# A change to a kernel

A Trainium2 kernel in raw Bass. Each change is traced through the code before it is run; then its result is given, and at the end why.

## The inputs

From the reference program:

~~~python
kernel_name = 'mk_adj_resnorm_d4_adj_r2_0249e4'
~~~

The reference program's inputs, by name, type and shape:

~~~text
x: float32 [8, 1024, 128]
adj: float32 [1024, 1024]
L0_gnn_weight: float32 [128, 128]
L0_gnn_bias: float32 [128]
L1_gnn_q: float32 [128, 128]
L1_gnn_k: float32 [128, 128]
L1_gnn_v: float32 [128, 128]
L2_gnn_g_w: float32 [257]
L2_gnn_g_b: float32 []
L2_gnn_weight: float32 [128, 128]
L2_gnn_bias: float32 [128]
L3_gnn_weight: float32 [3, 1, 128, 128]
L3_gnn_bias: float32 [1, 1, 128]
~~~

## The kernel

This version passes the check below. Parts that the changes do not touch are left out, as marked.

~~~python
import concourse.bass as bass
from concourse import mybir
from contextlib import ExitStack
import numpy as np
F32 = mybir.dt.float32
F16 = mybir.dt.float16
U32 = mybir.dt.uint32
ALU = mybir.AluOpType
ACT = mybir.ActivationFunctionType
AX = mybir.AxisListType
B, N, D = 8, 1024, 128
P = 128
C = N // P
HALF = 512
EPS = 1e-5
NORM_FLOOR = 1e-12
MIN_MAX = 1e-30
POW2_MASK = 0x7F800000
X_UP = 16.0
SUM_UP = 4096.0
SJ_UP = 1024.0
W_DOWN = 1.0 / 32
Q_DOWN = 1.0 / 4
ADJ_UP = 256.0
LAP_UP = 64.0
LO_UP = 2048.0
P_UP = 16.0
Y0_DOWN = 1.0 / 1024
Y2_DOWN = 1.0 / 1024
TANH_CAP = 8.0
ROOT, ARG, SHIFT = 5, 6, 7
LN_ARG = 5
LN_LINKS = 6
END = 4
L2_LINKS = 4
WEIGHTS_AT = 3
V_CHUNKS = 4
AVW = 130
RING = 4
AHEAD = 3
class Count:
    def __init__(self, eng, sem, b, per):
        self.eng, self.sem, self.base, self.per, self.n = eng, sem, b * per, per, 0
    def mark(self, ins):
        ins.then_inc(self.sem, 1)
        self.n += 1
    def wait(self):
        self.eng.wait_ge(self.sem, self.base + self.n)
    def link(self, ins):
        self.mark(ins)
        self.wait()
    def end(self):
        assert self.n == self.per, (self.n, self.per)
class Stage:
    def __init__(self, x3, xq, gr, pq, u, outb, acc):
        self.x3, self.xq, self.gr, self.pq, self.u, self.outb, self.acc = x3, xq, gr, pq, u, outb, acc
def adj_resnorm(nc, x, adj, w0, b0, q, k, v, gw, gb, w2, b2, w3, b3, out):
    ctx = ExitStack()
    with ctx:
        def sb(name, shape, dt=F32):
            return ctx.enter_context(nc.sbuf_tensor(name, shape, dt))
        def ps(name, shape):
            return ctx.enter_context(nc.psum_tensor(name, shape, F32))
        def sem(name):
            return ctx.enter_context(nc.semaphore(name))
# ... lines 66 to 81 left out
        c_w0, c_tanh, c_v, c_l2, c_u, c_o = (coef[:, j:j + 1] for j in range(6))
# ... lines 83 to 89 left out
        gr = sb("gr", [P, 2, N], F16)
# ... lines 91 to 95 left out
        x2 = sb("x2", [P, C, D])
# ... lines 97 to 107 left out
        xq = sb("xq", [P, 2, N], F16)
        pq = sb("pq", [P, C, D])
        u = sb("u", [P, C, D])
        outb = sb("outb", [P, C, D])
# ... lines 112 to 114 left out
        small = sb("small", [P, 5, 8, C])
# ... lines 116 to 120 left out
        r0 = ps("r0", [P, N])
        r1 = ps("r1", [P, N])
        av = ps("av", [P, 3, HALF])
        m7 = ps("m7", [P, HALF])
        r2 = av[:].rearrange("p a n -> p (a n)")[:, 0:N]
        def cd(ap):
            return ap.rearrange("p (c d) -> p c d", c=C)
        z_all = Stage(x3, xq, gr, pq, u, outb, r0)
        z_end = Stage(cd(att[:, 0]), x1T, p_hi[:, 0:2], cd(att[:, 1]), cd(att[:, 2]), cd(att[:, 3]), r1)
# ... lines 130 to 137 left out
        S = {n_: sem(n_) for n_ in names}
        adj_in = [sem(f"adj_in{c}") for c in range(C)]
        block = ctx.enter_context(nc.Block())
        def half(h):
            return slice(h * HALF, (h + 1) * HALF)
        def chunk(c):
            return slice(c * P, (c + 1) * P)
        def half_chunks(h):
            return slice(h * C // 2, (h + 1) * C // 2)
        def is_first(i, n):
            return isinstance(i, int) and i == n
        def iterations(eng, body):
            body(-1, True, False, False, False)
            body(0, True, True, False, False)
            body(1, True, True, True, False)
            body(2, True, True, True, True)
            with eng.Fori(3, B - 1) as i:
                body(i, True, True, True, True)
            body(B - 1, False, True, True, True)
        x_v = x.rearrange("b (c p) d -> b p c d", p=P)
        @block.sync
        def _(sp):
            sp.dma_start(x0[:], x_v[0]).then_inc(S["x_in"], 16)
            adj_v = adj.rearrange("(c p) m -> c p m", p=P)
            for c in range(C):
                sp.dma_start(adj_rows[:, c, :], adj_v[c]).then_inc(adj_in[c], 16)
                if c == 1:
                    for dst, src in ((b0_bc[:], b0), (b2_bc[:], b2), (b3_bc[:], b3.rearrange("a b d -> (a b d)")),
                                     (wj_bc[:], gw[0:D]), (wi_bc[:], gw[D:2 * D]),
                                     (wr_gb[:, 0:1], gw[2 * D:2 * D + 1]), (wr_gb[:, 1:2], gb)):
                        sp.dma_start(dst, src.partition_broadcast(P)).then_inc(S["w_in"], 16)
            out_v = out.rearrange("b (c p) d -> b p c d", p=P)
            def body(i, nxt, cur, prev, last):
                if nxt and cur:
                    sp.wait_ge(S["e0"], i + 1)
                    sp.dma_start(x0[:], x_v[i + 1]).then_inc(S["x_in"], 16)
                if last:
                    sp.wait_ge(S["ln3_a"], i - 1)
                    sp.dma_start(out_v[i - 2], outb[:]).then_inc(S["stored"], 16)
            iterations(sp, body)
            sp.wait_ge(S["ln3_a"], B - 1)
            sp.dma_start(out_v[B - 2], outb[:]).then_inc(S["stored"], 16)
            for h in range(2):
                sp.wait_ge(S["ln3_v"], h + 1)
                sp.wait_ge(S["ln3_a"], B + h)
                sp.dma_start(out_v[B - 1][:, half_chunks(h)], z_end.outb[:, half_chunks(h)]).then_inc(S["stored"], 16)
            sp.wait_ge(S["stored"], 16 * (B + 1))
        @block.gpsimd
        def _(pool):
            nc.gpsimd.memset(ident[:], 0.0).then_inc(S["ident_ok"], 1)
            pool.wait_ge(S["ident_ok"], 1)
            nc.gpsimd.affine_select(out=ident[:], in_=ident[:], compare_op=ALU.not_equal, fill=1.0, base=0,
                                    pattern=[[-1, P]], channel_multiplier=1).then_inc(S["ident_ok"], 1)
            nc.gpsimd.memset(minus_half[:], -0.5).then_inc(S["ident_ok"], 1)
            pool.wait_ge(S["ident_ok"], 3)
            def inverse_root(dst, src):
                return nc.gpsimd.tensor_tensor(dst, src, minus_half[:], ALU.pow)
            def norm_root(k_, b):
                pool.wait_ge(S[f"ln{k_}"], LN_LINKS * b + LN_ARG)
                inverse_root(small[:, k_, ROOT], small[:, k_, ARG]).then_inc(S[f"ln{k_}_r"], 1)
            def body(i, nxt, cur, prev, last):
                if is_first(i, B - 1):
                    return
                if prev:
                    norm_root(2, i - 1)
                if last:
                    norm_root(3, i - 2)
                if is_first(i, 0):
                    norm_root(1, i)
                if is_first(i, -1):
                    pool.wait_ge(S["deg_ok"], C)
                    inverse_root(dis[:], deg[:]).then_inc(S["dis_ok"], 1)
                if nxt:
                    pool.wait_ge(S["e0_c"], 8 * (i + 2))
                    inverse_root(small[:, 4, ROOT], small[:, 4, ARG]).then_inc(S["norm_r"], 1)
                if nxt:
                    norm_root(0, i + 1)
                if prev and cur:
                    norm_root(1, i)
            iterations(pool, body)
            norm_root(2, B - 2)
            norm_root(3, B - 3)
            norm_root(1, B - 1)
            norm_root(2, B - 1)
            norm_root(3, B - 2)
            for h in range(2):
                hc = half_chunks(h)
                pool.wait_ge(S["ln3"], LN_LINKS * (B - 1 + h) + LN_ARG)
                nc.gpsimd.tensor_tensor(small[:, END, ROOT, hc], small[:, END, ARG, hc], minus_half[:, hc],
                                        ALU.pow).then_inc(S["ln3_r"], 1)
        @block.scalar
        def _(act):
            for dst, src in ((q_sb, q), (k_sb, k)):
                act.dma_start(dst, src).then_inc(S["wq_in"], 16)
            for dst, src in ((w0_sb, w0), (v_sb, v), (w2_sb[:], w2)):
                act.dma_start(dst, src).then_inc(S["w_in"], 16)
            act.dma_start(w3_sb, w3.rearrange("k o c d -> c (k o) d")).then_inc(S["w_in"], 16)
            def copy(dst, src, scale=1.0, **more):
                return nc.scalar.activation(dst, src, ACT.Copy, scale=scale, **more)
            def x0_hi(b):
                act.wait_ge(S["x_st"], 5 * (b + 1))
                copy(x0s[:, 0], x0[:], xinv[:]).then_inc(S["x_hi"], 1)
            x0_hi(0)
            for c in range(C):
# ... lines 242 to 244 left out
                copy(adjT[:, :, chunk(c)], src, LO_UP * P_UP).then_inc(S["adj_cp"], 1)
            def degrees(first, last_):
                for c in range(first, last_):
                    copy(junk[:, c * N:(c + 1) * N], adj_rows[:, c, :], accum_out=deg[:, c:c + 1]).then_inc(S["deg_ok"], 1)
            def lap_hi_part(*rows):
                for c in rows:
                    act.wait_ge(S["lap_st"], 2 * (c + 1))
                    copy(lap[:, 0, c, :], (lap_f, lap_g)[c % 2]).then_inc(S["lap_hi"], 1)
            def norm(k_, b, t, first):
                act.wait_ge(S[f"ln{k_}"], LN_LINKS * (b + 1))
                for j in range(first, C):
                    l_ = nc.scalar.activation(t[:, j], t[:, j], ACT.Identity, scale=small[:, k_, ROOT, j:j + 1],
                                              bias=small[:, k_, SHIFT, j:j + 1])
                l_.then_inc(S[f"ln{k_}_a"], 1)
            def copy_x2(b):
                act.wait_ge(S["ln1_v"], b + 1)
                act.wait_ge(S["ln1_a"], b + 1)
                if not is_first(b, 0):
                    act.wait_ge(S["y2_mm"], 2 * b)
                copy(x2s[:, 0], x2[:], X_UP).then_inc(S["x2_hi"], 1)
            def y2_hi(b, h):
                act.wait_ge(S["y2_mm"], 2 * b + h + 1)
                copy(yT[:, 0, half(h)], m7[:], Y2_DOWN).then_inc(S["y2_hi"], 1)
            def x3t_hi(z, b, h):
                act.wait_ge(S["x3t_mm"], 2 * b + h + 1)
                copy(z.xq[:, 0, half(h)], z.acc[:, half(h)], X_UP).then_inc(S["x3t_hi"], 1)
            def r_hi(z, b, h):
                act.wait_ge(S["r_mm"], 2 * b + h + 1)
                copy(z.gr[:, 0, half(h)], r2[:, half(h)], W_DOWN).then_inc(S["r_hi"], 1)
            def p_copy(z, b):
                act.wait_ge(S["p_mm"], b + 1)
                copy(z.pq[:], cd(z.acc[:]), W_DOWN * Q_DOWN).then_inc(S["p_cp"], 1)
            def q_hi(z, b, h):
                act.wait_ge(S["q_ok"], 2 * b + h + 1)
                if h == 0:
                    act.wait_ge(S["u_mm"], b + 1)
                copy(cd(z.xq[:, 0])[:, half_chunks(h)], z.pq[:, half_chunks(h)]).then_inc(S["q_hi"], 1)
            def body(i, nxt, cur, prev, last):
                t8 = i * C
                def y2_half(h):
                    if h == 0:
                        act.wait_ge(S["p0_mm"], 2 * (i + 1))
                    y2_hi(i - 1, h)
                def y0_half(h):
                    act.wait_ge(S["y0_mm"], 2 * (i + 1) + h + 1)
                    if prev and h == 0:
                        act.wait_ge(S["p2_mm"], i)
                    copy(yT[:, 0, half(h)], r1[:, half(h)], Y0_DOWN).then_inc(S["y0_hi"], 1)
                def p_hi_part(t):
                    act.wait_ge(S["pm"], t8 + t + 1)
                    if not (is_first(i, 0) and t < RING):
                        act.wait_ge(S["av_mm"], t8 + t - RING + 1)
                    s = t % RING
                    copy(p_hi[:, s], att[:, s], 1.0 / LO_UP).then_inc(S["ph"], 1)
                if cur:
                    for t in range(C):
                        s = t % RING
                        act.wait_ge(S["s_mm"], t8 + t + 1)
                        if not (is_first(i, 0) and t < RING):
                            act.wait_ge(S["pl"], t8 + t - RING + 1)
                        nc.scalar.activation(att[:, s], (r1, r0)[t % 2][:], ACT.Tanh, scale=c_tanh).then_inc(S["th"], 1)
                        act.wait_ge(S["th"], t8 + t + 1)
                        nc.scalar.activation(att[:, s], att[:, s], ACT.Exp, scale=TANH_CAP).then_inc(S["ex"], 1)
# ... lines 308 to 338 left out
                if prev:
                    if last:
                        act.wait_ge(S["o_mm"], i - 1)
                    for h in range(2):
                        x3t_hi(z_all, i - 1, h)
# ... lines 344 to 354 left out
                if nxt:
                    norm(0, i + 1, x1, V_CHUNKS)
                    for h in range(2):
                        act.wait_ge(S["x1t_mm"], 2 * (i + 1) + h + 1)
                        copy(x1T[:, 0, half(h)], r1[:, half(h)], X_UP).then_inc(S["x1t_hi"], 1)
                if is_first(i, -1):
                    lap_hi_part(0)
# ... lines 362 to 365 left out
                if nxt:
                    for h in range(2):
                        act.wait_ge(S["g_mm"], 2 * (i + 1) + h + 1)
                        if prev and h == 0:
                            act.wait_ge(S["t_mm"], 2 * i)
                        copy(gr[:, 0, half(h)], r2[:, half(h)], W_DOWN).then_inc(S["g_hi"], 1)
                    if is_first(i, -1):
                        lap_hi_part(1)
                    for h in range(2):
                        act.wait_ge(S["v_mm"], 2 * (i + 1) + h + 1)
                        if cur and h == 0:
                            act.wait_ge(S["av_mm"], C * (i + 1))
                        copy(vhi[:, half_chunks(h), 0:D], cd(r1[:])[:, half_chunks(h)], W_DOWN).then_inc(S["v_hi"], 1)
                    act.wait_ge(S["v_hi"], 2 * (i + 2))
                    copy(vhs[:, :, 0:D], vhi[:, :, 0:D], 1.0 / LO_UP).then_inc(S["v_s"], 1)
                if prev and cur:
                    copy_x2(i)
            iterations(act, body)
            y2_hi(B - 2, 1)
            norm(2, B - 2, x3, V_CHUNKS)
            act.wait_ge(S["o_mm"], B - 2)
            for h in range(2):
                x3t_hi(z_all, B - 2, h)
            for h in range(2):
                r_hi(z_all, B - 2, h)
            act.wait_ge(S["q_lo"], 2 * (B - 2))
            p_copy(z_all, B - 2)
            norm(1, B - 1, x2, V_CHUNKS)
            copy_x2(B - 1)
            norm(3, B - 3, outb, 0)
            act.wait_ge(S["p2_mm"], B - 1)
            for h in range(2):
                y2_hi(B - 1, h)
            q_hi(z_all, B - 2, 0)
            norm(2, B - 1, z_end.x3, V_CHUNKS)
            for h in range(2):
                x3t_hi(z_end, B - 1, h)
            q_hi(z_all, B - 2, 1)
            for h in range(2):
                r_hi(z_end, B - 1, h)
            p_copy(z_end, B - 1)
            for h in range(2):
                q_hi(z_end, B - 1, h)
            norm(3, B - 2, outb, 0)
            for h in range(2):
                act.wait_ge(S["ln3"], LN_LINKS * (B + h))
                for j in range(h * C // 2 + 2, (h + 1) * C // 2):
                    l_ = nc.scalar.activation(z_end.outb[:, j], z_end.outb[:, j], ACT.Identity,
                                              scale=small[:, END, ROOT, j:j + 1], bias=small[:, END, SHIFT, j:j + 1])
                l_.then_inc(S["ln3_a"], 1)
        @block.vector
        def _(dve):
            tt = nc.vector.tensor_tensor
            ts = nc.vector.tensor_scalar
            stt = nc.vector.scalar_tensor_tensor
            def row(ap, n=C):
                return ap.unsqueeze(1).to_broadcast([P, n, D])
            def chunk_stats(k_, src, chunks=range(C)):
                for j in chunks:
                    l_ = nc.vector.bn_stats(stats[:, k_, j].rearrange("p a k -> p (a k)"), src[:, j])
                return l_
            def ln_stats(k_, b, src):
                chunk_stats(k_, src).then_inc(S[f"ln{k_}"], 1)
            def ln_arg(k_, b, cs=slice(0, C), at=None):
                ch = Count(dve, S[f"ln{k_}"], b, LN_ARG)
                ch.base, ch.n = LN_LINKS * b, 1
                ch.wait()
                at = k_ if at is None else at
                st, sm = stats[:, at, cs], small[:, at, :, cs]
                me, mo = st[:, :, 0, 1], st[:, :, 1, 1]
                tt(sm[:, 0], me, mo, ALU.add)
                tt(sm[:, 1], me, mo, ALU.subtract)
                ch.link(tt(sm[:, 2], st[:, :, 0, 2], st[:, :, 1, 2], ALU.add))
                tt(sm[:, 3], sm[:, 1], sm[:, 1], ALU.mult)
                ch.link(ts(sm[:, 4], sm[:, 0], -0.5, None, ALU.mult))
                ch.link(stt(sm[:, 0], sm[:, 3], D / 4.0, sm[:, 2], ALU.mult, ALU.add))
                ch.mark(ts(sm[:, ARG], sm[:, 0], 1.0 / D, EPS, ALU.mult, ALU.add))
                ch.end()
            def ln_begin(k_, b, src):
                ln_stats(k_, b, src)
                ln_arg(k_, b)
            def ln_shift(k_, b, cs=slice(0, C), at=None):
                dve.wait_ge(S[f"ln{k_}_r"], b + 1)
                sm = small[:, k_ if at is None else at, :, cs]
                tt(sm[:, SHIFT], sm[:, 4], sm[:, ROOT], ALU.mult).then_inc(S[f"ln{k_}"], 1)
            def ln_norm(k_, b, t):
                dve.wait_ge(S[f"ln{k_}"], LN_LINKS * (b + 1))
                sm = small[:, k_]
                for j in range(V_CHUNKS):
                    l_ = ts(t[:, j], t[:, j], sm[:, ROOT, j:j + 1], sm[:, SHIFT, j:j + 1], ALU.mult, ALU.add)
                l_.then_inc(S[f"ln{k_}_v"], 1)
            nc.vector.memset(ones[:], 1.0)
            nc.vector.memset(one_sj[:, :, 0:1], 1.0)
            nc.vector.memset(vhi[:, :, D:D + 1], 1.0)
            nc.vector.memset(vhs[:, :, D:D + 1], 1.0 / LO_UP).then_inc(S["const_ok"], 1)
            def x0_max(b):
                dve.wait_ge(S["x_in"], 16 * (b + 1))
                nc.vector.tensor_reduce(xmax[:], x0[:].rearrange("p c d -> p (c d)"), AX.X, ALU.max,
                                        apply_absolute_value=True).then_inc(S["x_max"], 1)
            def x0_scale_read(b):
                dve.wait_ge(S["x_sum"], b + 1)
                ts(xpow[:], m7[:, 4:5], MIN_MAX, None, ALU.max).then_inc(S["x_st"], 1)
            def x0_scales(b):
                ch = Count(dve, S["x_st"], b, 5)
                ch.n = 1
                ch.wait()
                ch.link(ts(xpow[:].bitcast(U32), xpow[:].bitcast(U32), POW2_MASK, None, ALU.bitwise_and))
                ch.link(nc.vector.reciprocal(xinv[:], xpow[:]))
                ch.mark(ts(c_y0[:], xpow[:], 1.0 / SUM_UP, None, ALU.mult))
                ch.mark(ts(xinv[:], xinv[:], SUM_UP, None, ALU.mult))
                ch.end()
            def x0_lo(b):
                dve.wait_ge(S["x_hi"], b + 1)
                stt(x0s[:, 1], x0[:], xinv[:], x0s[:, 0], ALU.mult, ALU.subtract).then_inc(S["x_lo"], 1)
            x0_max(0)
            dve.wait_ge(S["qk_t"], 1)
# ... lines 482 to 488 left out
            def weights_max():
                dve.wait_ge(S["w_in"], 16 * 11)
                tt(w3c[:, 2], w3_sb[:, 0], w3_sb[:, 2], ALU.subtract)
                nc.vector.tensor_copy(w3c[:, 0], w3_sb[:, 2])
                nc.vector.tensor_copy(w3c[:, 1], w3_sb[:, 1]).then_inc(S["m_cp"], 1)
                dve.wait_ge(S["m_cp"], 2)
                for j, w in enumerate((w0_sb, m_sb, v_sb, w2_sb[:], w3c.rearrange("p k d -> p (k d)"))):
                    nc.vector.tensor_reduce(wmax[:, j:j + 1], w, AX.X, ALU.max,
                                            apply_absolute_value=True).then_inc(S["w_max"], 1)
# ... lines 498 to 540 left out
            def lap_row(*rows):
                for c in rows:
                    f = (lap_f, lap_g)[c % 2]
                    if c >= 2:
                        dve.wait_ge(S["lap_lo"], c - 1)
                    stt(f, adjT[:, c, :], dis[:, c:c + 1], dis_bc, ALU.mult, ALU.mult).then_inc(S["lap_st"], 1)
                    dve.wait_ge(S["lap_st"], 2 * c + 1)
                    stt(f[:, chunk(c)], ident[:], LAP_UP, f[:, chunk(c)], ALU.mult, ALU.add).then_inc(S["lap_st"], 1)
            def lap_lo_part(*rows):
                for c in rows:
                    dve.wait_ge(S["lap_hi"], c + 1)
                    tt(lap[:, 1, c, :], (lap_f, lap_g)[c % 2], lap[:, 0, c, :], ALU.subtract).then_inc(S["lap_lo"], 1)
            def split_lo(dst, src, scale, hi, name, count):
                dve.wait_ge(S[name + "_hi"], count)
                stt(dst, src, scale, hi, ALU.mult, ALU.subtract).then_inc(S[name + "_lo"], 1)
            def y2_lo(b, h):
                split_lo(yT[:, 1, half(h)], m7[:], Y2_DOWN, yT[:, 0, half(h)], "y2", 2 * b + h + 1)
            def sums_read(b, src):
                dve.wait_ge(S["xx_mm"], b + 1)
                nc.vector.tensor_copy(xs[:, 0:3], src[:, 0:3]).then_inc(S["xb_c"], 1)
            def sums(b):
                ch = Count(dve, S["xb_c"], b, 2)
                ch.n = 1
                ch.wait()
                ts(xb[:, 0], xs[:, 0:1].to_broadcast([P, P]), 1.0 / X_UP, None, ALU.mult)
                ch.link(tt(xs[:, 3:4], xs[:, 1:2], xs[:, 2:3], ALU.add))
                ch.end()
                ts(xb[:, 1], xs[:, 3:4].to_broadcast([P, P]), wjp[:, 3:4], None, ALU.mult).then_inc(S["xb_ok"], 1)
            def l2_read(ch, b, src):
                dve.wait_ge(S["rr_mm"], b + 1)
                nc.vector.tensor_copy(tmp[:, 0], src[:, 0:P])
                ch.mark(tt(r2b[:], src[:, P:2 * P], b2_bc[:], ALU.add))
            def l2_rank_one(ch, z):
                ch.wait()
                for j in range(C):
                    l_ = stt(z.x3[:, j], tmp[:, 0], sig[:, j:j + 1], x2[:, j], ALU.mult, ALU.add)
                ch.mark(l_)
            def l2_row(ch, z):
                ch.wait()
                ch.link(tt(z.x3[:], z.x3[:], row(r2b[:]), ALU.add))
            def l2_end(ch, z, b):
                dve.wait_ge(S["p2_mm"], b + 1)
                ch.link(stt(z.x3[:], cd(z.acc[:]), c_l2, z.x3[:], ALU.mult, ALU.add))
                ch.end()
            def x3t_lo(z, b, h):
                split_lo(z.xq[:, 1, half(h)], z.acc[:, half(h)], X_UP, z.xq[:, 0, half(h)], "x3t", 2 * b + h + 1)
            def r_lo(z, b, h):
                split_lo(z.gr[:, 1, half(h)], r2[:, half(h)], W_DOWN, z.gr[:, 0, half(h)], "r", 2 * b + h + 1)
            def u_part(z, b):
                dve.wait_ge(S["u_mm"], b + 1)
                stt(z.u[:], cd(r2), c_u, row(b3_bc[:]), ALU.mult, ALU.add).then_inc(S["u_ok"], 1)
            def q_part(z, b, h):
                hc = half_chunks(h)
                dve.wait_ge(S["t_mm"], 2 * b + h + 1)
                dve.wait_ge(S["p_cp"], b + 1)
                stt(z.pq[:, hc], cd(z.acc[:])[:, hc], 2.0 * Q_DOWN / LAP_UP, z.pq[:, hc],
                    ALU.mult, ALU.add).then_inc(S["q_ok"], 1)
            def q_lo(z, b, h):
                hc = half_chunks(h)
                dve.wait_ge(S["q_hi"], 2 * b + h + 1)
                tt(cd(z.xq[:, 1])[:, hc], z.pq[:, hc], cd(z.xq[:, 0])[:, hc], ALU.subtract).then_inc(S["q_lo"], 1)
            def row_sums(b):
                ch = Count(dve, S["e1a_c"], b, 2)
                dve.wait_ge(S["av_mm"], C * (b + 1))
                for k_ in range(3):
                    w = min(3, C - 3 * k_)
                    l_ = nc.vector.reciprocal(rsum[:, 3 * k_:3 * k_ + w], av[:, k_, D:D + AVW * (w - 1) + 1:AVW])
                ch.link(l_)
                ch.link(ts(rinv[:], rsum[:, 0:C], c_v, None, ALU.mult))
                ch.end()
            def attention_residual(j):
                o = (j % 3) * AVW
                return stt(x2[:, j], av[:, j // 3, o:o + D], rinv[:, j:j + 1], x1[:, j], ALU.mult, ALU.add)
            def sj_step(ch, b, step):
                if step == 0:
                    dve.wait_ge(S["ln1_a"], b + 1)
                    dve.wait_ge(S["ln1_v"], b + 1)
                    ch.link(tt(tmp[:], x2[:], row(wj_bc[:]), ALU.mult))
                if step == 1:
                    ch.link(nc.vector.tensor_reduce(sj[:], tmp[:], AX.X, ALU.add))
                    nc.vector.tensor_copy(one_sj[:, :, 1], sj[:])
                if step == 2:
                    ch.link(tt(tmp[:], x2[:], row(wi_bc[:]), ALU.mult))
                    tt(one_sj[:, :, 2], sj[:], one_sj[:, :, 1], ALU.subtract)
                if step == 3:
                    ch.link(nc.vector.tensor_reduce(sig[:], tmp[:], AX.X, ALU.add))
                    ch.link(ts(sig[:], sig[:], wr_gb[:, 1:2], None, ALU.add))
                    ch.end()
            def x2_lo(b):
                dve.wait_ge(S["x2_hi"], b + 1)
                stt(x2s[:, 1], x2[:], X_UP, x2s[:, 0], ALU.mult, ALU.subtract).then_inc(S["e1b"], 1)
            def body(i, nxt, cur, prev, last):
                t8 = i * C
                def mask(t):
                    dve.wait_ge(S["ex"], t8 + t + 1)
                    s = t % RING
                    tt(att[:, s], att[:, s], adjT[:, t, :], ALU.mult).then_inc(S["pm"], 1)
                def p_lo_part(t):
                    dve.wait_ge(S["ph"], t8 + t + 1)
                    s = t % RING
                    stt(p_lo[:, s], p_hi[:, s], -LO_UP, att[:, s], ALU.mult, ALU.add).then_inc(S["pl"], 1)
                if prev:
                    l2_ch = Count(dve, S["l2_c"], i - 1, L2_LINKS)
                if cur:
                    sj_ch = Count(dve, S["sj_c"], i, 5)
                def relu_residual():
                    dve.wait_ge(S["fa"], i - 1)
                    if not is_first(i, 2):
                        dve.wait_ge(S["stored"], 16 * (i - 2))
                    stt(outb[:], u[:], 0.0, x3[:], ALU.max, ALU.add).then_inc(S["f_c"], 1)
                def finish_stats():
                    dve.wait_ge(S["f_c"], i - 1)
                    ln_stats(3, i - 2, outb)
# ... lines 654 to 693 left out
                def y0_half(h):
                    split_lo(yT[:, 1, half(h)], r1[:, half(h)], Y0_DOWN, yT[:, 0, half(h)], "y0", 2 * (i + 1) + h + 1)
# ... lines 696 to 734 left out
                    def y_half(h):
                        hc = half_chunks(h)
                        dve.wait_ge(S["p0_mm"], 2 * (i + 1) + h + 1)
                        return stt(x1[:, hc], cd(r1[:])[:, hc], c_y, row(b0_bc[:], C // 2), ALU.mult, ALU.add)
# ... lines 739 to 786 left out
                if is_first(i, -1):
                    dve.wait_ge(S["dbc_mm"], 1)
                    ts(dis_bc, r0[:], -LAP_UP / (LO_UP * P_UP), None, ALU.mult).then_inc(S["diag_ok"], 1)
                    dve.wait_ge(S["diag_ok"], 2)
                if prev:
# ... lines 792 to 804 left out
                def x1t_half(h):
                    split_lo(x1T[:, 1, half(h)], r1[:, half(h)], X_UP, x1T[:, 0, half(h)], "x1t", 2 * (i + 1) + h + 1)
# ... lines 807 to 846 left out
            ln_arg(3, B - 3)
            row_sums(B - 1)
            for j in range(C):
                l_ = attention_residual(j)
                if j == C // 2:
                    ln_shift(2, B - 2)
            l_.then_inc(S["e1a"], 1)
            ln_norm(2, B - 2, x3)
            dve.wait_ge(S["e1a"], B)
            ln_begin(1, B - 1, x2)
            for h in range(2):
                x3t_lo(z_all, B - 2, h)
            ln_shift(3, B - 3)
            ln_shift(1, B - 1)
            ln_norm(1, B - 1, x2)
            for h in range(2):
                r_lo(z_all, B - 2, h)
            sj_ch = Count(dve, S["sj_c"], B - 1, 5)
            sj_step(sj_ch, B - 1, 0)
            x2_lo(B - 1)
            u_part(z_all, B - 2)
            for k_ in range(1, 4):
                sj_step(sj_ch, B - 1, k_)
            y2_lo(B - 1, 0)
            sums_read(B - 1, av[:, 2])
            sums(B - 1)
            l2_ch = Count(dve, S["l2_c"], B - 1, L2_LINKS)
            l2_read(l2_ch, B - 1, av[:, 2])
            dve.wait_ge(S["pl"], C * B)
            l2_rank_one(l2_ch, z_end)
            y2_lo(B - 1, 1)
            l2_row(l2_ch, z_end)
            l2_end(l2_ch, z_end, B - 1)
            ln_begin(2, B - 1, z_end.x3)
            q_part(z_all, B - 2, 0)
            ln_shift(2, B - 1)
            ln_norm(2, B - 1, z_end.x3)
            q_part(z_all, B - 2, 1)
            q_lo(z_all, B - 2, 0)
            for h in range(2):
                x3t_lo(z_end, B - 1, h)
            q_lo(z_all, B - 2, 1)
            for h in range(2):
                r_lo(z_end, B - 1, h)
            u_part(z_end, B - 1)
            for h in range(2):
                q_part(z_end, B - 1, h)
            for h in range(2):
                q_lo(z_end, B - 1, h)
            dve.wait_ge(S["o_mm"], B - 1)
            stt(u[:], cd(r0[:]), c_o, u[:], ALU.mult, ALU.add).then_inc(S["fa"], 1)
            dve.wait_ge(S["fa"], B - 1)
            dve.wait_ge(S["stored"], 16 * (B - 2))
            stt(outb[:], u[:], 0.0, x3[:], ALU.max, ALU.add).then_inc(S["f_c"], 1)
            dve.wait_ge(S["f_c"], B - 1)
            ln_begin(3, B - 2, outb)
            ln_shift(3, B - 2)
            z = z_end
            def end_half(h):
                hc = half_chunks(h)
                dve.wait_ge(S["o_mm"], B + h)
                stt(z.u[:, hc], cd(z.acc[:])[:, hc], c_o, z.u[:, hc], ALU.mult, ALU.add).then_inc(S["fa"], 1)
                dve.wait_ge(S["fa"], B + h)
                stt(z.outb[:, hc], z.u[:, hc], 0.0, z.x3[:, hc], ALU.max, ALU.add).then_inc(S["f_c"], 1)
                dve.wait_ge(S["f_c"], B + h)
                chunk_stats(END, z.outb, range(h * C // 2, (h + 1) * C // 2)).then_inc(S["ln3"], 1)
                ln_arg(3, B - 1 + h, hc, END)
            def end_norm(h):
                hc = half_chunks(h)
                ln_shift(3, B - 1 + h, hc, END)
                dve.wait_ge(S["ln3"], LN_LINKS * (B + h))
                for j in range(h * C // 2, h * C // 2 + 2):
                    l_ = ts(z.outb[:, j], z.outb[:, j], small[:, END, ROOT, j:j + 1], small[:, END, SHIFT, j:j + 1],
                            ALU.mult, ALU.add)
                l_.then_inc(S["ln3_v"], 1)
            for h in range(2):
                end_half(h)
                end_norm(h)
        @block.tensor
        def _(pe):
            mm = nc.tensor.matmul
            pe.wait_ge(S["ident_ok"], 3)
            pe.wait_ge(S["wq_in"], 32)
            nc.tensor.transpose(m7[:, 0:P], q_sb, ident[:])
            nc.tensor.transpose(m7[:, P:2 * P], k_sb, ident[:]).then_inc(S["qk_t"], 1)
            pe.wait_ge(S["qk_c"], 1)
            pe.wait_ge(S["x_max"], 1)
            pe.wait_ge(S["const_ok"], 1)
            mm(m7[:, 4:5], ones[:], xmax[:], start=True, stop=True).then_inc(S["x_sum"], 1)
            mm(m7[:, 2 * P:3 * P], qT, kT, start=True, stop=True).then_inc(S["m_mm"], 1)
            def split_product(dst, s_hi, s_lo, m_hi, m_lo, start, stop):
                mm(dst, s_hi, m_hi, start=start, stop=False, skip_group_check=True)
                mm(dst, s_hi, m_lo, start=False, stop=False, skip_group_check=True)
                return mm(dst, s_lo, m_hi, start=False, stop=stop, skip_group_check=True)
            def transpose_half(dst, src, h):
                for j in range(h * C // 2, (h + 1) * C // 2):
                    l_ = nc.tensor.transpose(dst[:, chunk(j)], src[:, j], ident[:])
                return l_
            def project_half(dst, srcT, w_hi, w_lo, h):
                for j in range(h * C // 2, (h + 1) * C // 2):
                    l_ = split_product(dst[:, chunk(j)], srcT[:, 0, chunk(j)], srcT[:, 1, chunk(j)], w_hi, w_lo, True, True)
                return l_
            def project(dst, srcT, w_hi, w_lo):
                project_half(dst, srcT, w_hi, w_lo, 0)
                return project_half(dst, srcT, w_hi, w_lo, 1)
            def apply_laplacian(dst, src, first, last_):
                for j in range(first, last_):
                    for m in range(C):
                        l_ = split_product(dst[:, chunk(j)], lap[:, 0, m, chunk(j)], lap[:, 1, m, chunk(j)],
                                           src[:, 0, chunk(m)], src[:, 1, chunk(m)], m == 0, m == C - 1)
                return l_
            def adj_x0(h, first=0, last_=C):
                own = [m for m in range(C) if m // (C // 2) == h]
                order = own + [m for m in range(C) if m not in own]
# ... lines 961 to 968 left out
                if last_ == C:
                    l_.then_inc(S["y0_mm"], 1)
            def adj_x2_part(b, part):
                h, m0 = part // 4, 2 * (part % 4)
                if part == 4:
                    pe.wait_ge(S["y2_lo"], 2 * b + 1)
                for m in range(m0, m0 + 2):
                    l_ = split_product(m7[:], x2s[:, 0, m], x2s[:, 1, m], a_hi[:, m, half(h)], a_lo[:, m, half(h)],
                                       m == 0, m == C - 1)
                if part % 4 == 3:
                    l_.then_inc(S["y2_mm"], 1)
            def sum_x2(dst):
                for j in range(C):
                    mm(dst[:, 0:3], x2s[:, 0, j], one_sj[:, j], start=(j == 0), stop=False, skip_group_check=True)
                    l_ = mm(dst[:, 0:2], x2s[:, 1, j], one_sj[:, j, 0:2], start=False, stop=(j == C - 1),
                            skip_group_check=True)
                l_.then_inc(S["xx_mm"], 1)
            def sums_w2(dst, b):
                pe.wait_ge(S["xb_ok"], b + 1)
                mm(dst[:, 0:P], xb[:, 0], w2_sb[:], start=True, stop=True)
                mm(dst[:, P:2 * P], xb[:, 1], w2_sb[:], start=True, stop=True).then_inc(S["rr_mm"], 1)
# ... lines 990 to 1009 left out
            def body(i, nxt, cur, prev, last):
                t8 = i * C
                def scores(t):
                    if t == 0:
                        pe.wait_ge(S["v_lo"], 2 * (i + 1))
                    elif t == 1:
                        if last:
                            pe.wait_ge(S["fa"], i - 1)
                    else:
                        pe.wait_ge(S["th"], t8 + t - 1)
# ... lines 1020 to 1024 left out
                def attend(t):
# ... lines 1026 to 1037 left out
                    l_.then_inc(S["av_mm"], 1)
                def adj_x2(part):
                    if part == 0:
                        pe.wait_ge(S["l2_c"], L2_LINKS * (i - 1) + 1)
                    adj_x2_part(i - 1, part)
                def sums():
                    pe.wait_ge(S["e1b"], i)
                    if last:
                        pe.wait_ge(S["y2_lo"], 2 * (i - 1))
                    sum_x2(m7)
                late = is_first(i, 0) or is_first(i, 1)
# ... lines 1049 to 1053 left out
                if nxt and cur:
                    if last:
                        pe.wait_ge(S["y2_lo"], 2 * (i - 1))
                    pe.wait_ge(S["x_max"], i + 2)
                    mm(m7[:, 4:5], ones[:], xmax[:], start=True, stop=True).then_inc(S["x_sum"], 1)
# ... lines 1059 to 1086 left out
                if prev:
                    pe.wait_ge(S["y2_lo"], 2 * i)
                    if cur:
                        pe.wait_ge(S["th"], t8 + C)
                    elif last:
                        pe.wait_ge(S["fa"], i - 1)
                    project(r0, yT, w2s[:, 0], w2s[:, 1]).then_inc(S["p2_mm"], 1)
                if nxt:
                    if cur:
# ... lines 1096 to 1099 left out
                def layer0_half(h):
                    pe.wait_ge(S["y0_lo"], 2 * (i + 1) + h + 1)
                    project_half(r1, yT, w0s[:, 0], w0s[:, 1], h).then_inc(S["p0_mm"], 1)
                if nxt:
                    if is_first(i, -1):
# ... lines 1105 to 1109 left out
                if prev:
                    pe.wait_ge(S["ln2_v"], i)
                    transpose_half(r0, x3, 0).then_inc(S["x3t_mm"], 1)
                    pe.wait_ge(S["ln2_a"], i)
                    transpose_half(r0, x3, 1).then_inc(S["x3t_mm"], 1)
                if nxt:
                    layer0_half(1)
                if prev:
                    if cur:
                        pe.wait_ge(S["e1a"], i + 1)
                    for h in range(2):
                        pe.wait_ge(S["x3t_lo"], 2 * (i - 1) + h + 1)
                        project_half(r2, xq, w3s[:, 0, 0], w3s[:, 0, 1], h).then_inc(S["r_mm"], 1)
                    project(r0, xq, w3s[:, 1, 0], w3s[:, 1, 1]).then_inc(S["p_mm"], 1)
                    pe.wait_ge(S["r_lo"], 2 * i - 1)
                    project_half(r2, xq, w3s[:, 2, 0], w3s[:, 2, 1], 0)
                    pe.wait_ge(S["r_lo"], 2 * i)
                    project_half(r2, xq, w3s[:, 2, 0], w3s[:, 2, 1], 1).then_inc(S["u_mm"], 1)
                    pe.wait_ge(S["p_cp"], i)
                    if is_first(i, 1):
                        pe.wait_ge(S["lap_lo"], C)
                    apply_laplacian(r0, gr, 0, C // 2).then_inc(S["t_mm"], 1)
                    apply_laplacian(r0, gr, C // 2, C - 1)
                if is_first(i, -1):
# ... lines 1134 to 1137 left out
                if nxt:
                    pe.wait_ge(S["ln0_v"], i + 2)
                    transpose_half(r1, x1, 0).then_inc(S["x1t_mm"], 1)
                    pe.wait_ge(S["ln0_a"], i + 2)
                    transpose_half(r1, x1, 1).then_inc(S["x1t_mm"], 1)
                if prev:
                    apply_laplacian(r0, gr, C - 1, C).then_inc(S["t_mm"], 1)
                if nxt:
                    if prev:
                        pe.wait_ge(S["u_ok"], i)
                    for h in range(2):
                        pe.wait_ge(S["x1t_lo"], 2 * (i + 1) + h + 1)
                        split_product(r2[:, half(h)], ms[:, 0], ms[:, 1], x1T[:, 0, half(h)], x1T[:, 1, half(h)],
                                      True, True).then_inc(S["g_mm"], 1)
                    for h in range(2):
                        project_half(r1, x1T, vs[:, 0], vs[:, 1], h).then_inc(S["v_mm"], 1)
                if prev:
                    pe.wait_ge(S["q_lo"], 2 * i)
                    apply_laplacian(r0, xq, 0, C).then_inc(S["o_mm"], 1)
            def x3_t(z, b):
                pe.wait_ge(S["ln2_v"], b + 1)
                transpose_half(z.acc, z.x3, 0).then_inc(S["x3t_mm"], 1)
                pe.wait_ge(S["ln2_a"], b + 1)
                transpose_half(z.acc, z.x3, 1).then_inc(S["x3t_mm"], 1)
            def r_product(z, b):
                for h in range(2):
                    pe.wait_ge(S["x3t_lo"], 2 * b + h + 1)
                    project_half(r2, z.xq, w3s[:, 0, 0], w3s[:, 0, 1], h).then_inc(S["r_mm"], 1)
            def p_u_products(z, b):
                project(z.acc, z.xq, w3s[:, 1, 0], w3s[:, 1, 1]).then_inc(S["p_mm"], 1)
                pe.wait_ge(S["r_lo"], 2 * b + 1)
                project_half(r2, z.xq, w3s[:, 2, 0], w3s[:, 2, 1], 0)
                pe.wait_ge(S["r_lo"], 2 * b + 2)
                project_half(r2, z.xq, w3s[:, 2, 0], w3s[:, 2, 1], 1).then_inc(S["u_mm"], 1)
            iterations(pe, body)
            pe.wait_ge(S["y2_lo"], 2 * (B - 1))
            pe.wait_ge(S["th"], C * B)
            project(r0, yT, w2s[:, 0], w2s[:, 1]).then_inc(S["p2_mm"], 1)
            x3_t(z_all, B - 2)
            pe.wait_ge(S["e1a"], B)
            r_product(z_all, B - 2)
            p_u_products(z_all, B - 2)
            pe.wait_ge(S["e1b"], B)
            for part in range(4):
                adj_x2_part(B - 1, part)
            pe.wait_ge(S["sj_c"], 5 * B)
            sum_x2(av[:, 2])
            pe.wait_ge(S["p_cp"], B - 1)
            apply_laplacian(r0, gr, 0, 1)
            for part in range(4, 8):
                adj_x2_part(B - 1, part)
            sums_w2(av[:, 2], B - 1)
            apply_laplacian(r0, gr, 1, 2)
            pe.wait_ge(S["y2_lo"], 2 * B)
            project(r1, yT, w2s[:, 0], w2s[:, 1]).then_inc(S["p2_mm"], 1)
            apply_laplacian(r0, gr, 2, C // 2).then_inc(S["t_mm"], 1)
            apply_laplacian(r0, gr, C // 2, C).then_inc(S["t_mm"], 1)
            x3_t(z_end, B - 1)
            pe.wait_ge(S["u_ok"], B - 1)
            r_product(z_end, B - 1)
            p_u_products(z_end, B - 1)
            pe.wait_ge(S["p_cp"], B)
            for h in range(2):
                apply_laplacian(r1, z_end.gr, h * C // 2, (h + 1) * C // 2).then_inc(S["t_mm"], 1)
            pe.wait_ge(S["q_lo"], 2 * (B - 1))
            apply_laplacian(r0, xq, 0, C).then_inc(S["o_mm"], 1)
            pe.wait_ge(S["q_lo"], 2 * B)
            for h in range(2):
                apply_laplacian(r1, z_end.xq, h * C // 2, (h + 1) * C // 2).then_inc(S["o_mm"], 1)
_INS = ["x", "adj", "L0_gnn_weight", "L0_gnn_bias", "L1_gnn_q", "L1_gnn_k", "L1_gnn_v", "L2_gnn_g_w", "L2_gnn_g_b",
        "L2_gnn_weight", "L2_gnn_bias", "L3_gnn_weight", "L3_gnn_bias"]
def kernel(**inputs):
    import numpy as _np
    import concourse.bacc as _bacc
    from concourse import mybir as _mybir
    from concourse.bass_utils import run_bass_kernel_spmd as _run
    nc = _bacc.Bacc("TRN2", target_bir_lowering=False, num_devices=1)
    arrays, args = {}, []
    for name in _INS:
        a = _np.ascontiguousarray(inputs[name])
        if a.ndim == 0:
            a = a.reshape(1)
        arrays[f"in_{name}"] = a
        args.append(nc.dram_tensor(f"in_{name}", a.shape, _mybir.dt.from_np(a.dtype), kind="ExternalInput").ap())
    args.append(nc.dram_tensor("out_0", (B, N, D), _mybir.dt.float32, kind="ExternalOutput").ap())
    adj_resnorm(nc, *args)
    r = _run(nc, [arrays], core_ids=[0])
    return r.results[0]["out_0"]
~~~

## The check

Each version is built for the chip and then run in the instruction-level simulator with its race detector on. The run must end, and the outputs must be finite and agree with the reference within bounds. A version can fail by a data race, a semaphore race, a deadlock, NaN or inf, wrong values, a read of memory that it has not written, or a refusal by the build. The simulator fills memory that was never written with NaN and refuses most reads of bytes that still belong to an earlier tile.

## Change 1, to the kernel above

~~~diff
--- before.py
+++ after.py
@@ -31,6 +31,7 @@
 ROOT, ARG, SHIFT = 5, 6, 7
 LN_ARG = 5
 LN_LINKS = 6
+END_PARTS = ((0, 6), (6, 8))
 END = 4
 L2_LINKS = 4
 WEIGHTS_AT = 3
@@ -177,10 +178,10 @@
             iterations(sp, body)
             sp.wait_ge(S["ln3_a"], B - 1)
             sp.dma_start(out_v[B - 2], outb[:]).then_inc(S["stored"], 16)
-            for h in range(2):
+            for h, (first, end) in enumerate(END_PARTS):
                 sp.wait_ge(S["ln3_v"], h + 1)
                 sp.wait_ge(S["ln3_a"], B + h)
-                sp.dma_start(out_v[B - 1][:, half_chunks(h)], z_end.outb[:, half_chunks(h)]).then_inc(S["stored"], 16)
+                sp.dma_start(out_v[B - 1][:, first:end], z_end.outb[:, first:end]).then_inc(S["stored"], 16)
             sp.wait_ge(S["stored"], 16 * (B + 1))
         @block.gpsimd
         def _(pool):
@@ -220,9 +221,9 @@
             norm_root(1, B - 1)
             norm_root(2, B - 1)
             norm_root(3, B - 2)
-            for h in range(2):
-                hc = half_chunks(h)
-                pool.wait_ge(S["ln3"], LN_LINKS * (B - 1 + h) + LN_ARG)
+            for h, part in enumerate(END_PARTS):
+                hc = slice(*part)
+                pool.wait_ge(S["ln3"], LN_LINKS * (B - 1) + LN_ARG * (h + 1))
                 nc.gpsimd.tensor_tensor(small[:, END, ROOT, hc], small[:, END, ARG, hc], minus_half[:, hc],
                                         ALU.pow).then_inc(S["ln3_r"], 1)
         @block.scalar
@@ -386,12 +387,12 @@
             act.wait_ge(S["o_mm"], B - 2)
             for h in range(2):
                 x3t_hi(z_all, B - 2, h)
+            norm(1, B - 1, x2, V_CHUNKS)
+            copy_x2(B - 1)
             for h in range(2):
                 r_hi(z_all, B - 2, h)
             act.wait_ge(S["q_lo"], 2 * (B - 2))
             p_copy(z_all, B - 2)
-            norm(1, B - 1, x2, V_CHUNKS)
-            copy_x2(B - 1)
             norm(3, B - 3, outb, 0)
             act.wait_ge(S["p2_mm"], B - 1)
             for h in range(2):
@@ -407,9 +408,9 @@
             for h in range(2):
                 q_hi(z_end, B - 1, h)
             norm(3, B - 2, outb, 0)
-            for h in range(2):
-                act.wait_ge(S["ln3"], LN_LINKS * (B + h))
-                for j in range(h * C // 2 + 2, (h + 1) * C // 2):
+            for h, (first, end) in enumerate(END_PARTS):
+                act.wait_ge(S["ln3"], LN_LINKS * (B - 1) + 2 * LN_ARG + 1 + h)
+                for j in range((first + end) // 2, end):
                     l_ = nc.scalar.activation(z_end.outb[:, j], z_end.outb[:, j], ACT.Identity,
                                               scale=small[:, END, ROOT, j:j + 1], bias=small[:, END, SHIFT, j:j + 1])
                 l_.then_inc(S["ln3_a"], 1)
@@ -426,9 +427,9 @@
                 return l_
             def ln_stats(k_, b, src):
                 chunk_stats(k_, src).then_inc(S[f"ln{k_}"], 1)
-            def ln_arg(k_, b, cs=slice(0, C), at=None):
+            def ln_arg(k_, b, cs=slice(0, C), at=None, before=0):
                 ch = Count(dve, S[f"ln{k_}"], b, LN_ARG)
-                ch.base, ch.n = LN_LINKS * b, 1
+                ch.base, ch.n = LN_LINKS * b + before, 1
                 ch.wait()
                 at = k_ if at is None else at
                 st, sm = stats[:, at, cs], small[:, at, :, cs]
@@ -444,9 +445,9 @@
             def ln_begin(k_, b, src):
                 ln_stats(k_, b, src)
                 ln_arg(k_, b)
-            def ln_shift(k_, b, cs=slice(0, C), at=None):
+            def ln_shift(k_, b):
                 dve.wait_ge(S[f"ln{k_}_r"], b + 1)
-                sm = small[:, k_ if at is None else at, :, cs]
+                sm = small[:, k_]
                 tt(sm[:, SHIFT], sm[:, 4], sm[:, ROOT], ALU.mult).then_inc(S[f"ln{k_}"], 1)
             def ln_norm(k_, b, t):
                 dve.wait_ge(S[f"ln{k_}"], LN_LINKS * (b + 1))
@@ -859,22 +860,22 @@
             ln_shift(3, B - 3)
             ln_shift(1, B - 1)
             ln_norm(1, B - 1, x2)
+            x2_lo(B - 1)
             for h in range(2):
                 r_lo(z_all, B - 2, h)
             sj_ch = Count(dve, S["sj_c"], B - 1, 5)
-            sj_step(sj_ch, B - 1, 0)
-            x2_lo(B - 1)
-            u_part(z_all, B - 2)
-            for k_ in range(1, 4):
+            for k_ in range(3):
                 sj_step(sj_ch, B - 1, k_)
             y2_lo(B - 1, 0)
+            sj_step(sj_ch, B - 1, 3)
+            u_part(z_all, B - 2)
             sums_read(B - 1, av[:, 2])
             sums(B - 1)
             l2_ch = Count(dve, S["l2_c"], B - 1, L2_LINKS)
             l2_read(l2_ch, B - 1, av[:, 2])
             dve.wait_ge(S["pl"], C * B)
+            y2_lo(B - 1, 1)
             l2_rank_one(l2_ch, z_end)
-            y2_lo(B - 1, 1)
             l2_row(l2_ch, z_end)
             l2_end(l2_ch, z_end, B - 1)
             ln_begin(2, B - 1, z_end.x3)
@@ -902,26 +903,29 @@
             ln_begin(3, B - 2, outb)
             ln_shift(3, B - 2)
             z = z_end
-            def end_half(h):
-                hc = half_chunks(h)
+            def end_part(h, first, end):
+                hc = slice(first, end)
                 dve.wait_ge(S["o_mm"], B + h)
-                stt(z.u[:, hc], cd(z.acc[:])[:, hc], c_o, z.u[:, hc], ALU.mult, ALU.add).then_inc(S["fa"], 1)
+                stt(z.u[:, hc], cd((r1[:], r2)[h])[:, hc], c_o, z.u[:, hc], ALU.mult, ALU.add).then_inc(S["fa"], 1)
                 dve.wait_ge(S["fa"], B + h)
                 stt(z.outb[:, hc], z.u[:, hc], 0.0, z.x3[:, hc], ALU.max, ALU.add).then_inc(S["f_c"], 1)
                 dve.wait_ge(S["f_c"], B + h)
-                chunk_stats(END, z.outb, range(h * C // 2, (h + 1) * C // 2)).then_inc(S["ln3"], 1)
-                ln_arg(3, B - 1 + h, hc, END)
-            def end_norm(h):
-                hc = half_chunks(h)
-                ln_shift(3, B - 1 + h, hc, END)
-                dve.wait_ge(S["ln3"], LN_LINKS * (B + h))
-                for j in range(h * C // 2, h * C // 2 + 2):
+                chunk_stats(END, z.outb, range(first, end)).then_inc(S["ln3"], 1)
+                ln_arg(3, B - 1, hc, END, LN_ARG * h)
+            def end_norm(h, first, end):
+                dve.wait_ge(S["ln3_r"], B + h)
+                sm = small[:, END, :, first:end]
+                links = LN_LINKS * (B - 1) + 2 * LN_ARG + 1 + h
+                tt(sm[:, SHIFT], sm[:, 4], sm[:, ROOT], ALU.mult).then_inc(S["ln3"], 1)
+                dve.wait_ge(S["ln3"], links)
+                for j in range(first, (first + end) // 2):
                     l_ = ts(z.outb[:, j], z.outb[:, j], small[:, END, ROOT, j:j + 1], small[:, END, SHIFT, j:j + 1],
                             ALU.mult, ALU.add)
                 l_.then_inc(S["ln3_v"], 1)
-            for h in range(2):
-                end_half(h)
-                end_norm(h)
+            for h, part in enumerate(END_PARTS):
+                end_part(h, *part)
+            for h, part in enumerate(END_PARTS):
+                end_norm(h, *part)
         @block.tensor
         def _(pe):
             mm = nc.tensor.matmul
@@ -1163,8 +1167,9 @@
                 for h in range(2):
                     pe.wait_ge(S["x3t_lo"], 2 * b + h + 1)
                     project_half(r2, z.xq, w3s[:, 0, 0], w3s[:, 0, 1], h).then_inc(S["r_mm"], 1)
-            def p_u_products(z, b):
+            def p_product(z):
                 project(z.acc, z.xq, w3s[:, 1, 0], w3s[:, 1, 1]).then_inc(S["p_mm"], 1)
+            def u_product(z, b):
                 pe.wait_ge(S["r_lo"], 2 * b + 1)
                 project_half(r2, z.xq, w3s[:, 2, 0], w3s[:, 2, 1], 0)
                 pe.wait_ge(S["r_lo"], 2 * b + 2)
@@ -1176,34 +1181,38 @@
             x3_t(z_all, B - 2)
             pe.wait_ge(S["e1a"], B)
             r_product(z_all, B - 2)
-            p_u_products(z_all, B - 2)
+            p_product(z_all)
             pe.wait_ge(S["e1b"], B)
             for part in range(4):
                 adj_x2_part(B - 1, part)
+            u_product(z_all, B - 2)
+            pe.wait_ge(S["p_cp"], B - 1)
+            apply_laplacian(r0, gr, 0, 1)
             pe.wait_ge(S["sj_c"], 5 * B)
             sum_x2(av[:, 2])
-            pe.wait_ge(S["p_cp"], B - 1)
-            apply_laplacian(r0, gr, 0, 1)
             for part in range(4, 8):
                 adj_x2_part(B - 1, part)
             sums_w2(av[:, 2], B - 1)
-            apply_laplacian(r0, gr, 1, 2)
+            apply_laplacian(r0, gr, 1, 3)
             pe.wait_ge(S["y2_lo"], 2 * B)
             project(r1, yT, w2s[:, 0], w2s[:, 1]).then_inc(S["p2_mm"], 1)
-            apply_laplacian(r0, gr, 2, C // 2).then_inc(S["t_mm"], 1)
+            apply_laplacian(r0, gr, 3, C // 2).then_inc(S["t_mm"], 1)
             apply_laplacian(r0, gr, C // 2, C).then_inc(S["t_mm"], 1)
             x3_t(z_end, B - 1)
             pe.wait_ge(S["u_ok"], B - 1)
             r_product(z_end, B - 1)
-            p_u_products(z_end, B - 1)
+            p_product(z_end)
+            u_product(z_end, B - 1)
             pe.wait_ge(S["p_cp"], B)
             for h in range(2):
                 apply_laplacian(r1, z_end.gr, h * C // 2, (h + 1) * C // 2).then_inc(S["t_mm"], 1)
             pe.wait_ge(S["q_lo"], 2 * (B - 1))
             apply_laplacian(r0, xq, 0, C).then_inc(S["o_mm"], 1)
             pe.wait_ge(S["q_lo"], 2 * B)
-            for h in range(2):
-                apply_laplacian(r1, z_end.xq, h * C // 2, (h + 1) * C // 2).then_inc(S["o_mm"], 1)
+            for h, (first, end) in enumerate(END_PARTS):
+                if h == 1:
+                    pe.wait_ge(S["u_ok"], B)
+                apply_laplacian((r1, r2)[h], z_end.xq, first, end).then_inc(S["o_mm"], 1)
 _INS = ["x", "adj", "L0_gnn_weight", "L0_gnn_bias", "L1_gnn_q", "L1_gnn_k", "L1_gnn_v", "L2_gnn_g_w", "L2_gnn_g_b",
         "L2_gnn_weight", "L2_gnn_bias", "L3_gnn_weight", "L3_gnn_bias"]
 def kernel(**inputs):
~~~

### Trace

1. Hunks in order.
- `END_PARTS = ((0, 6), (6, 8))` is a new module constant.
- SP: the last two stores cover chunks 0:6 and 6:8 of `z_end.outb`.
- Pool: the last two roots use these parts and wait on `ln3` at new counts.
- ACT: `norm(1, B - 1, ...)` and `copy_x2(B - 1)` move ahead of `r_hi` and `p_copy`; the end norm has new chunk ranges and `ln3` counts.
- DVE helpers: `ln_arg` gains `before`; `ln_shift` loses `cs` and `at`.
- DVE tail: `x2_lo` moves ahead of `r_lo`, `u_part` goes after all the `sj` steps, `y2_lo(.,0)` sits between `sj` steps 2 and 3, and `y2_lo(.,1)` precedes `l2_rank_one`.
- DVE end: both `end_part`s run before both `end_norm`s; the second part reads `r2`.
- PE: `p_u_products` is split; `u_product`, `sum_x2` and the slices of `apply_laplacian(r0, gr, ...)` are reordered; the last product goes to `r1` (0:6) and `r2` (6:8) after a wait on `u_ok`.

2. `ln3` counts with B = 8. Batches 0..6 give 6 each, so 42 stands after `ln_shift(3, B - 2)`. Part 0: `chunk_stats` gives 43; `ln_arg` has base 42, n = 1, three links and one mark, reaching 47, and `ch.end()` sees n = 5. Part 1: stats gives 48; base is 42 + 5 = 47, the wait is for 48, and the last mark is 52. `end_norm(0)` makes 53 and `end_norm(1)` 54. Pool waits `42 + 5*(h+1)` = 47 and 52. ACT waits `42 + 10 + 1 + h` = 53 and 54, and DVE's `links` are the same. All increments come from DVE, a strict FIFO queue, so each count names one instruction.

3. Other end counts. `ln3_r`: seven roots, then 8 and 9; DVE waits `B + h` = 8, 9. `ln3_a`: 7 from `norm(3, ...)`, then 8, 9; SP waits 8, 9. `ln3_v`: 1 and 2. `stored`: 7 whole stores and 2 partial ones, 9 × 16 = `16 * (B + 1)`. The `fa` and `f_c` waits are `B + h`, each after its own increment. These agree.

4. Chunks normalised. Part 0: DVE takes 0,1,2 and ACT 3,4,5. Part 1: DVE takes 6, ACT 7. All eight are covered once, `l_` is bound in each loop, and SP stores 0:6 and 6:8. Could DVE's norm of chunk 6 or ACT's of 7 touch bytes that the first store reads? The store reads 0:6 only, and the raw write of 6:8 by `end_part(1)` is also disjoint.

5. Pool and DVE on `small[:, END]`: Pool reads ARG and writes ROOT, columns 0:6, while DVE's `ln_arg` for part 1 writes columns 6:8 of rows 0..4 and ARG. The columns are disjoint. DVE reads ROOT only after `ln3_r`, and ACT reads ROOT and SHIFT after 53 or 54, which follow that wait and the SHIFT write. `minus_half[:, hc]` has lengths 6 and 2, matching both operands.

6. The last product. `apply_laplacian(r1, z_end.xq, 0, 6)` starts at `q_lo` >= 16, which DVE reaches after both `q_part(z_end, ...)`, the last readers of `r1`. Part 1 writes chunks 6 and 7 of `r2`, that is columns 768..1023 in the second bank of `av`. Readers of `r2` before it: `r_hi`/`r_lo` of batch 7 (waited for in `u_product` by `r_lo` 15 and 16) and `u_part(z_end, B - 1)`, whose increment makes `u_ok` = 8. `pe.wait_ge(S["u_ok"], B)` orders that read before the write. No later write reaches `r2`.

7. Bank conflict at the end? `end_part(0)` reads chunks 0:6 over both banks of `r1` once `o_mm` is 8; PE is by then writing `r2`, other banks. `end_part(1)` waits `o_mm` 9, the last product. The Trainium skill's PSUM page says that two engines on one bank and quadrant collide even at disjoint columns; keeping both parts in `r1` would have done that, but `(r1, r2)[h]` separates them. DVE's `cd((r1[:], r2)[h])[:, hc]` picks the same tensors and chunks as PE.

8. ACT's move. `norm(1, 7)` waits `ln1` 48, which needs `ln_shift(1, 7)`. DVE issues that after `x3t_lo`, which needs `x3t_hi`, still ahead on ACT. Pool's order is roots 2 (b=6), 3 (b=5), 1 (b=7), and DVE's `ln_arg(3, B - 3)` comes before `ln_begin(1, B - 1, x2)` in its tail. `copy_x2(7)` waits `ln1_v` and `ln1_a` 8 and `y2_mm` 14. Did removing the `r_mm` and `p_mm` waits in front of it leave the write of `x2s[:, 0]` exposed? Batch 6's PE readers are `sum_x2` and `adj_x2`; `adj_x2` part 0 waits `l2_c`, which follows the sums, and `y2_mm` 14 marks its last part. The Trainium skill's TensorE page says matmuls complete in program order, so 14 covers them.

9. `x2_lo` earlier. It waits `x2_hi` 8. ACT issues that after `ln1_v` and its own `ln1_a`, so all eight chunks of `x2` are final, and `y2_mm` 14 covers `x2s[:, 1]` as well. `e1b` 8 releases PE's parts 0..3 into `m7`, whose previous contents were read by `y2_lo` 14, waited for at PE's tail start.

10. Cross-engine cycle? PE: `r_product`, `p_product`, `e1b`, parts 0..3, `u_product` (needs `r_lo` 13, 14), `p_cp` 7, one chunk of `r0`, `sj_c` 40, `sum_x2`, parts 4..7. DVE: `x2_lo`, `r_lo`, `sj` 0..2, `y2_lo(7,0)`, `sj` 3, `u_part`. `sj_c` 40 comes after `y2_lo(7,0)`, which needs `y2_hi` 15, which needs `y2_mm` 15 from part 3: PE issued that before the `sj_c` wait. ACT before `y2_hi` must pass `r_hi`, `p_copy` (`p_mm`, issued before `e1b`), `norm(3, 5)` (its shift is already issued on DVE) and `p2_mm` 7 (done). It closes without a cycle.

11. The rest of the chain: `u_part` needs `u_mm` 7, issued before PE's `sj_c` wait. `sums_read` needs `xx_mm`, after `sj_c` 40. PE's parts 4..7 wait `y2_lo` 15, already given. `sums_w2` waits `xb_ok` from `sums`; DVE's `l2_read` waits `rr_mm`; then `y2_lo(7,1)` needs `y2_hi` 16, from `y2_mm` 16, issued before `sums_w2`. PE's `y2_lo` 16 precedes project into `r1`, and `l2_end` waits `p2_mm` 8. Progress continues.

12. DVE's own hazards. `sj` step 2 links its `tmp` product before step 3 reduces it; `y2_lo` between touches only `yT` and `m7`. `l2_read` overwrites `tmp[:, 0]` after `ch.link` of `sig`. `l2_rank_one` begins with `ch.wait()` and `l2_row` does too, so losing the instruction between them exposes nothing. The `l2_c` count is 1+1+1+1 = 4, and `sj` gives 5 links.

13. PE's middle banks. `u_product` writes `r2` by halves after `r_lo` of each. `apply_laplacian(r0, gr, 0, 1)` needs both halves of `gr` (`r_lo` 14, waited in `u_product`) and `p_cp` 7. `sum_x2(av[:, 2])` uses the third `av` bank while `u_part` reads the first two; that bank's attention reads ended at `e1a` 8. Chunks 0, 1..2, 3, 4..7 of `r0` are each done once, and `t_mm` still rises after 3 and after 7.

14. `u_part` later: it writes `u`, whose next read is the `fa` update on DVE; PE's `r_product(z_end, ...)` waits `u_ok` 7, with nothing on DVE before it that needs that product. Callers of the removed `ln_shift` arguments: all the printed ones pass two. Part of the bodies is left out, and nothing printed points there.

15. Weighing: the riskiest access is the write of chunks 6 and 7 to `r2` while DVE reads `r1`; the wait on `u_ok` B and the separate banks close it. The new `ln3` numbering agrees on Pool, ACT and DVE, and the reordered tail has no cycle. The forecast is a pass.

Verdict before the run: it passes the check (chance of passing: 91 in 100).

### Result

The version passed the check.

## Why change 1 passed

A near version failed with a data race:

~~~text
PsumBankConflict: PSUM bank conflict (core 0): DVE READ(r1) and the earlier PE WRITE(r1) both use PSUM bank 3, partitions 0-31, and nothing orders them: the earlier instruction is PE instruction #7418 and engine DVE is only synchronized with PE instructions through #7396.
Prior Instruction I-7663 :  PE Matmult out=[dt.float32@r1_set+768:[[1024, 128], [1, 128]]] in=[dt.float16@x1T_set+896:[[2048, 128], [1, 128]], dt.float16@lap_set+7936:[[16384, 128], [1, 128]]] start_tensor_calc=False stop_tensor_calc=False tile_size=(128, 128) tile_position=(0, 0) 
[cut]
~~~

From that version to this one:

~~~diff
--- before.py
+++ after.py
@@ -907,5 +907,5 @@
                 hc = slice(first, end)
                 dve.wait_ge(S["o_mm"], B + h)
-                stt(z.u[:, hc], cd(z.acc[:])[:, hc], c_o, z.u[:, hc], ALU.mult, ALU.add).then_inc(S["fa"], 1)
+                stt(z.u[:, hc], cd((r1[:], r2)[h])[:, hc], c_o, z.u[:, hc], ALU.mult, ALU.add).then_inc(S["fa"], 1)
                 dve.wait_ge(S["fa"], B + h)
                 stt(z.outb[:, hc], z.u[:, hc], 0.0, z.x3[:, hc], ALU.max, ALU.add).then_inc(S["f_c"], 1)
@@ -1210,6 +1210,8 @@
             apply_laplacian(r0, xq, 0, C).then_inc(S["o_mm"], 1)
             pe.wait_ge(S["q_lo"], 2 * B)
-            for first, end in END_PARTS:
-                apply_laplacian(r1, z_end.xq, first, end).then_inc(S["o_mm"], 1)
+            for h, (first, end) in enumerate(END_PARTS):
+                if h == 1:
+                    pe.wait_ge(S["u_ok"], B)
+                apply_laplacian((r1, r2)[h], z_end.xq, first, end).then_inc(S["o_mm"], 1)
 _INS = ["x", "adj", "L0_gnn_weight", "L0_gnn_bias", "L1_gnn_q", "L1_gnn_k", "L1_gnn_v", "L2_gnn_g_w", "L2_gnn_g_b",
         "L2_gnn_weight", "L2_gnn_bias", "L3_gnn_weight", "L3_gnn_bias"]
~~~

The most fragile place is the uneven split `END_PARTS = ((0, 6), (6, 8))`. Each of `r1`'s two 512-column banks holds four chunks, so part 0 ends inside the second bank. DVE's first `end_part` reads chunks 4 and 5 there after `o_mm` reaches 8, while PE may already be writing chunks 6 and 7.

The near version kept both parts in `r1`. Its message names this pair: a DVE read of `r1` against a PE write at `r1_set+768`, chunk 6, in bank 3, with DVE synchronized only through #7396 and the write at #7418. The columns are disjoint. The rule that decides is the message's, and the Trainium skill's PSUM page agrees: two engines on one bank and quadrant must be ordered, whatever the columns.

This version writes part 1 through `apply_laplacian((r1, r2)[h], ...)` and reads it through `cd((r1[:], r2)[h])`, so the overlap falls in different banks. `r2` still had a reader, `u_part(z_end, B - 1)`; `pe.wait_ge(S["u_ok"], B)` orders that read first. A version with the bank change but without this wait is not run. The old kernel's split at four chunks put each half in its own bank.

On a chip. No chip run of this version is shown, and a pass in the simulator leaves that open.

The trace in hindsight. The forecast was right. Step 7 decided it: it stated that keeping both parts in `r1` would collide even at disjoint columns, which is what the near version's message shows. Step 6 closed the other side with `u_ok` 8.

Recounted: `ln3` runs 42, 47, 52, 53, 54; `stored` ends at 9 × 16; `sj_c` ends at 40; `y2_mm` 15 precedes PE's `sj_c` wait.

Steps 8 and 14 rest partly on bodies that are left out: the calls of `sum_x2` and `adj_x2` there, and unseen callers of `ln_shift`. The pass settles, for the simulator, the doubts about those callers and about a cycle in the reordered tail.

To carry over. When a split of PSUM work between a writing and a reading engine moves off a bank boundary, check which banks the early part's read shares with the late part's write, and if the late part moves to another tensor, check that its last readers are waited for.
